# A change to a kernel

A Trainium2 kernel in raw Bass. Each change is traced through the code before it is run; then its result is given, and at the end why.

## The inputs

From the reference program:

~~~python
kernel_name = 'mk_rec_standalone_d1_rec_r8_4a066f'
_drawn_inputs = setup_inputs
def setup_inputs(seed: int=0):
    np.random.seed(seed)
    _w = jnp.asarray
    def _rec_inputs():
        import jax
        import jax.numpy as jnp
        _rk = jax.random.key(seed)
        r_x = -0.000292821 + 1.00034 * jax.random.normal(jax.random.fold_in(_rk, 1), (2048, 1024), jnp.float32)
        r_user_indices = jax.random.randint(jax.random.fold_in(_rk, 2), (2048,), 1, 9999, jnp.int32)
        r_item_indices = jax.random.randint(jax.random.fold_in(_rk, 3), (2048,), 2, 9994, jnp.int32)
        return (r_x, r_user_indices, r_item_indices)
    r_x, r_user_indices, r_item_indices = _rec_inputs()
    def _L0_rec_setup():
        import jax, jax.numpy as jnp
        import numpy as np
        IN_F = 1024
        OUT_F = 1024
        R = 16
        NUM_USERS = 1250
        NUM_ITEMS = 1250
        BATCH = 512
        SCALING = 32.0 / 16.0
        key = jax.random.key(seed)
        ks = jax.random.split(key, 9)
        return {'x': jax.random.normal(ks[0], (BATCH, IN_F), dtype=jnp.float32), 'user_indices': jax.random.randint(ks[1], (BATCH,), 0, NUM_USERS, dtype=jnp.int32), 'item_indices': jax.random.randint(ks[2], (BATCH,), 0, NUM_ITEMS, dtype=jnp.int32), 'W_base': jax.random.normal(ks[3], (OUT_F, IN_F), dtype=jnp.float32) * 0.02, 'b_base': jax.random.normal(ks[4], (OUT_F,), dtype=jnp.float32) * 0.02, 'A': jax.random.normal(ks[5], (R, IN_F), dtype=jnp.float32) * 0.02, 'B_user': jax.random.normal(ks[6], (NUM_USERS, OUT_F, R), dtype=jnp.float32) * 0.02, 'B_item': jax.random.normal(ks[7], (NUM_ITEMS, OUT_F, R), dtype=jnp.float32) * 0.02, 'W_common': jax.random.normal(ks[8], (OUT_F, R), dtype=jnp.float32) * 0.02}
    _L0_rec_all = _L0_rec_setup()
    _L0_rec_in = {k: v for k, v in _L0_rec_all.items() if k in ('W_base', 'b_base', 'A', 'B_user', 'B_item', 'W_common')}
    del _L0_rec_all
    return {'r_x': r_x, 'r_user_indices': r_user_indices, 'r_item_indices': r_item_indices, 'L0_rec_W_base': _L0_rec_in['W_base'], 'L0_rec_b_base': _L0_rec_in['b_base'], 'L0_rec_A': _L0_rec_in['A'], 'L0_rec_B_user': _L0_rec_in['B_user'], 'L0_rec_B_item': _L0_rec_in['B_item'], 'L0_rec_W_common': _L0_rec_in['W_common']}
def setup_inputs(seed=0):
    import zlib
    import numpy as np
    out = dict(_drawn_inputs(seed))
    spreads = {}
    factors = {}
    for name, (base, spread) in spreads.items():
        noise = np.random.default_rng([zlib.crc32(name.encode()), seed]).standard_normal(out[name].shape)
        drawn = base * np.exp(spread * noise) if base else spread * noise
        out[name] = jnp.asarray(drawn.astype(out[name].dtype))
    for name, factor in factors.items():
        out[name] = (out[name] * factor).astype(out[name].dtype)
    return out
~~~

## The kernel

This version passes the check below. Parts that the changes do not touch are left out, as marked.

~~~python
from contextlib import ExitStack
import concourse.bass as bass
from concourse import mybir
P = 128
BATCH, IN_F, OUT_F, R = 2048, 1024, 1024, 16
ROWS = 1250
TABLES = 2
KC = IN_F // P
BANK = 512
HALVES = OUT_F // BANK
TILES = BATCH // P
COLS = TILES * TABLES
UT = 2
UNITS = TILES // UT
US = UT * P
RING = 4
LOW_RING = 2
AFTER = 4
SPREAD = 6
FIRST = ((0, 1), (1, 2), (2, 4), (4, 6), (6, 8))
PIECES = 2
ORDER = (0, 1, 2, 3, 4, 5, 7, 6)
WIDE = 6
SETS = 6
SINGLE = 4
BROUGHT = 4
HALVED = 5
SETC = 6
ACC_OF = (0, 1, 2, 0, 1)
ACCS = 3
HALF = P // TABLES
ADDS = SINGLE + TABLES
GROUPS = SETS + 1
RB = 2
CHUNKS = R // RB
CHUNK = RB * OUT_F
SLOTS = 4
TABLE_CHUNKS = TABLES * ROWS * CHUNKS
ABSENT = float(1 << 19)
INFO = 2 + 2 * R
MAINS = 3
BLOCKS = 8
LEFT = 32
BIAS_LO, BIAS_HI = R, R + 1
NLT = UT * P + P
TURNS_A = ("at0", "at1", "lt0", "at2", "lt1", "lt2", "at3", "lt3", "at4", "lt4", "at5", "lt5", "at6", "lt6", "at7", "lt7")
TURNS_B = ("rank", "rows0", "rows1", "a0", "a1", "a2", "ent0", "ent1", "a3", "a4", "rows2", "a5", "ent2", "ent3", "a6",
           "ent4", "a7", "ent5")
ROWS_FIRST = 3
def cols_of(s):
    if s < SINGLE:
        return [((s // TABLES) * WIDE + j, s % TABLES) for j in range(WIDE)]
    t0 = (SINGLE // TABLES) * WIDE + (s - SINGLE) * UT
    if s == BROUGHT:
        return [(t0 + j // TABLES, j % TABLES) for j in range(UT * TABLES)]
    return [(t0 + j % UT, j // UT) for j in range(UT * TABLES)]
def tile_at(n):
    return ORDER[n // UT] * UT + n % UT
def turn_of(t):
    return ORDER.index(t // UT) * UT + t % UT
def piece_of(u, h):
    n = KC // PIECES
    return FIRST[h] if u == 0 else (h * n, (h + 1) * n)
def last_piece(u):
    return (len(FIRST) if u == 0 else PIECES) - 1
def low_pieces(u, h):
    return h + 1 if u == 0 else len(FIRST) + (u - 1) * PIECES + h + 1
def high_pieces(u, h):
    return low_pieces(u, h) - 1
def rec_kernel(nc, idx, x_t, w_t, a_t, bias, common_t, table, out):
    f32, f32r, i32, bf16 = mybir.dt.float32, mybir.dt.float32r, mybir.dt.int32, mybir.dt.bfloat16
    ALU, ACT, AX = mybir.AluOpType, mybir.ActivationFunctionType, mybir.AxisListType
    table_chunks = table.rearrange("n (c k) -> (n c) k", c=CHUNKS)
    ctx = ExitStack()
    with ctx:
        def sb(name, shape, dt=f32):
            return ctx.enter_context(nc.sbuf_tensor(name, shape, dt))
        def two(name, shape):
            size = 4
            for n in shape[1:]:
                size *= n
            at, _ = nc.bump_sbuf(size)
            return (nc.alloc_sbuf_tensor_at(name + "_raw", shape, f32, offset=at),
                    nc.alloc_sbuf_tensor_at(name, shape, f32r, offset=at))
        def pb(name, shape):
            return ctx.enter_context(nc.psum_tensor(name, shape, f32))
        def sem(name):
            return ctx.enter_context(nc.semaphore(name))
        x_raw, x_lo = two("x_lo", [P, RING, KC, US])
        w_raw, w_lo = two("w_lo", [P, KC, OUT_F])
        x_hi_raw, x_hi = two("x_hi", [P, RING, KC, US])
        acc = sb("acc", [P, ACCS, OUT_F])
        w_hi = sb("w_hi", [P, KC, OUT_F], f32r)
        sums = [acc[:, i, :] for i in ACC_OF] + [x_raw[:, AFTER % RING, KC // 2:KC, :].rearrange("p k b -> p (k b)")]
        done_x = [x_hi_raw[:, (AFTER + j) % RING, :, :].rearrange("p k b -> p (k b)") for j in range(UT)]
        brought_sums = [[done_x[j][:, tab * OUT_F:(tab + 1) * OUT_F] for tab in range(TABLES)] for j in range(UT)]
        set_sums = nc.dram_tensor("set_sums", (P, OUT_F), f32).ap()
        rows = sb("rows", [P, SLOTS, CHUNK])
        a_hl = sb("a_hl", [P, KC, 2 * R], f32r)
        out_sb = sb("out_sb", [P, 2, OUT_F])
        last_raw = out_sb[:, 0, :]
        left_raw = out_sb[:, 1, 0:BANK]
        last_w = sb("last_w", [P, OUT_F], f32r)
        left_w = sb("left_w", [P, BANK], f32r)
        at_sb = sb("at_sb", [2 * R, US])
# ... lines 106 to 116 left out
        last_mask = sb("last_mask", [P, COLS])
        in_set = sb("in_set", [P, GROUPS, SETC], bf16)
        out_set = sb("out_set", [P, GROUPS, SETC])
        position = sb("position", [P, GROUPS, SETC])
        place = sb("place", [P, GROUPS, SETC])
        far_off = sb("far_off", [P, TABLES, UT])
        total = sb("total", [P, GROUPS])
        info = sb("info", [P, TILES, TABLES, INFO], f32r)
        sample = sb("sample", [P, TILES])
        count = sb("count", [P, US], bf16)
        ident = sb("ident", [P, P])
        chunk_no = sb("chunk_no", [P, CHUNKS])
        minus = sb("minus", [P, 1])
        onehot = sb("onehot", [P, 2, SETC, P], f32r)
        fetch = sb("fetch", [P, SETS, CHUNKS], i32)
        to_row = sb("to_row", [P, ADDS], i32)
        back = sb("back", [P, UT * TABLES], i32)
        a_entry = sb("a_entry", [P, SETS, R])
        ones_f = rows[:, 0, 0:P]
        spare = rows[:, 3, 0:GROUPS * SETC].rearrange("p (s j) -> p s j", j=SETC)
        ones = rows[:, 2, 0:P // 2].bitcast(bf16)
        below = rows[:, 2, P // 2:P].bitcast(bf16)
        a_raw = rows[:, 1, 0:KC * R].rearrange("p (k r) -> p k r", r=R)
        longest = sb("longest", [P, 1])
        longest_i = sb("longest_i", [P, 1], i32)
        over_small = x_raw[:, (AFTER + 1) % RING, 1, :]
        over_set = over_small[:, 0:GROUPS * SETC].rearrange("p (s j) -> p s j", j=SETC)
        over = over_small[:, 64:64 + COLS]
        over_chunk = over_small[:, 96:96 + COLS]
        over_fetch_all = x_raw[:, (AFTER + 1) % RING, 0, :].bitcast(i32).rearrange("p (c k) -> p c k", k=CHUNKS)
        over_fetch = sb("over_fetch", [P, TABLES, CHUNKS], i32)
        over_a = over_small[:, 128:128 + TABLES * R].rearrange("p (b r) -> p b r", r=R)
        main_ps = [pb(f"main_ps{i}", [P, OUT_F]) for i in range(MAINS)]
        ps_a = pb("ps_a", [P, BANK])
        ps_b = pb("ps_b", [P, BANK])
# ... lines 152 to 166 left out
        brought = [sem(f"brought{j}") for j in range(UT)]
        ones_made, consts_ready, cleared = sem("ones_made"), sem("consts_ready"), sem("cleared")
        CONSTS = 9
        bf_ones_made = sem("bf_ones_made")
        x_hi_done, w_hi_done, a_hi_done, shared_hi = sem("x_hi_done"), sem("w_hi_done"), sem("a_hi_done"), sem("shared_hi")
        x_lo_done, w_lo_done, a_lo_done, shared_lo = sem("x_lo_done"), sem("w_lo_done"), sem("a_lo_done"), sem("shared_lo")
        common_spread, evacuated = sem("common_spread"), sem("evacuated")
        bank_a_filled, bank_a_taken = sem("bank_a_filled"), sem("bank_a_taken")
# ... lines 175 to 177 left out
        fetch_ready, back_ready = sem("fetch_ready"), sem("back_ready")
        rows_used, done_x_cleared, longest_ready = sem("rows_used"), sem("done_x_cleared"), sem("longest_ready")
        tile_done = sem("tile_done")
        over_ready, over_used = sem("over_ready"), sem("over_used")
        over_gathered = [sem(f"over_gathered{i}") for i in range(2)]
        over_stored, over_cleared, over_turn = sem("over_stored"), sem("over_cleared"), sem("over_turn")
        def x_piece(buf, u, h):
            k0, k1 = piece_of(u, h)
            return buf[:, u % RING, k0:k1, :]
        def turn_a(name):
            return TURNS_A.index(name)
        def turn_b(name):
            return TURNS_B.index(name)
        def stored_by(t):
            return 16 * (t // 2 + 1)
# ... lines 193 to 195 left out
        def _(sp):
            def load_x(u, h):
                if u >= RING:
                    sp.wait_ge(tile_done, UT * (u - RING + 1))
                k0, k1 = piece_of(u, h)
                at, n = (u * KC + k0) * US, (k1 - k0) * US
                done = x0_loaded[h] if u == 0 else x_loaded[u % RING][h]
                sp.dma_start(x_piece(x_raw, u, h), x_t[:, at:at + n].rearrange("p (k b) -> p k b", b=US)).then_inc(done, 16)
            def load_w(k):
                sp.dma_start(w_raw[:, k, :], w_t[:, k, :]).then_inc(w_loaded[k], 16)
            def store(n):
                t = tile_at(n)
                sp.wait_ge(evacuated, n + 1)
                sp.dma_start(out[t * P:(t + 1) * P, :], out_sb[:, n % 2, :]).then_inc(stored[n % 2], 16)
# ... lines 210 to 227 left out
            for block_no, rows_of in enumerate((0, 0, 1, 1, 2, 2, 0, 1)):
# ... lines 229 to 231 left out
                else:
                    sp.dma_start(to, table[(rows_of + 1) * ROWS - 1, :].rearrange("(r o) -> r o", r=R)).then_inc(last_loaded, 16)
            sp.wait_ge(cleared, 1)
            for q in range(UT * HALVES):
                o = slice(q % HALVES * BANK, (q % HALVES + 1) * BANK)
                sp.dma_start(left_raw[q * LEFT:q * LEFT + R, :], common_t[:, o]).then_inc(left_loaded, 16)
                for bias_row in (BIAS_LO, BIAS_HI):
# ... lines 239 to 257 left out
            t = tile_at(n)
            for half in range(HALVES):
                o = slice(half * BANK, (half + 1) * BANK)
                sp.wait_ge(evacuated, n + 1 + half)
# ... lines 262 to 266 left out
        def _(pool):
# ... lines 268 to 276 left out
                      allow_small_or_imprecise_dtypes=True).then_inc(consts_ready, 1)
            pool.iota(sample[:, :], pattern=[[P, TILES]], base=0, channel_multiplier=1,
                      allow_small_or_imprecise_dtypes=True).then_inc(consts_ready, 1)
            pool.iota(count[:, :], pattern=[[1, US]], base=1, channel_multiplier=0,
                      allow_small_or_imprecise_dtypes=True).then_inc(consts_ready, 1)
            pool.iota(chunk_no[:, :], pattern=[[1, CHUNKS]], base=0, channel_multiplier=0,
                      allow_small_or_imprecise_dtypes=True).then_inc(consts_ready, 1)
            pool.affine_select(out=ident[:, :], in_=ones_f, compare_op=ALU.is_equal, fill=0.0, base=0,
                               pattern=[[1, P]], channel_multiplier=-1).then_inc(consts_ready, 1)
            pool.memset(left_raw, 0.0).then_inc(cleared, 1)
            pool.memset(left[:, :, :, :], 0.0).then_inc(cleared, 1)
            pool.memset(minus[:, :], 0.0).then_inc(cleared, 1)
            pool.wait_ge(cleared, 3)
            for bias_row in (BIAS_LO, BIAS_HI):
                pool.memset(left[:, :, :, bias_row:bias_row + 1], 1.0).then_inc(cleared, 1)
            pool.wait_ge(cleared, 5)
            for q in range(UT * HALVES):
                pool.memset(minus[q * LEFT:q * LEFT + BIAS_HI, :], -1.0).then_inc(cleared, 1)
            def gather(s, chunks):
                pool.wait_ge(fetch_ready, s + 1)
                for c in chunks:
                    n = s * CHUNKS + c
                    if n >= SLOTS:
                        pool.wait_ge(rows_used, n - SLOTS + 1)
                    pool.indirect_dma_start(
                        out=rows[:, n % SLOTS, :], out_offset=None, in_=table_chunks,
                        in_offset=bass.IndirectOffsetOnAxis(ap=fetch[:, s, c:c + 1], axis=0),
                        bounds_check=TABLE_CHUNKS - 1, oob_is_err=False).then_inc(gathered[n % SLOTS], 16)
            def add_to_out(s):
                pool.wait_ge(rows_used, (s + 1) * CHUNKS)
                pool.wait_ge(bank_b_taken, turn_b(f"rows{s}" if s < ROWS_FIRST else f"ent{s}") + 1)
                n = turn_of(cols_of(s)[-1][0])
                pool.wait_ge(stored[n % 2], stored_by(n))
                pool.wait_ge(stored[(n - 1) % 2], stored_by(n - 1))
                first = s if s < SINGLE else SINGLE
                for half in range(TABLES if s == HALVED else 1):
                    p = slice(half * HALF, (half + 1) * HALF) if s == HALVED else slice(0, P)
                    if first + half:
                        pool.wait_ge(added, 16 * (first + half))
                    pool.indirect_dma_start(
                        out=out, out_offset=bass.IndirectOffsetOnAxis(ap=to_row[0:p.stop - p.start, first + half:first + half + 1], axis=0),
                        in_=sums[s][p, :], in_offset=None, compute_op=ALU.add).then_inc(added, 16)
            def clear_done_x(j):
                pool.wait_ge(tile_done, UT * (AFTER + j + 1))
                pool.memset(done_x[j], 0.0).then_inc(done_x_cleared, 1)
            def bring_back():
                pool.wait_ge(set_written, 16)
                pool.wait_ge(back_ready, 1)
                pool.wait_ge(done_x_cleared, UT)
                for j in range(UT):
                    for tab in range(TABLES):
                        at = j * TABLES + tab
                        pool.indirect_dma_start(
                            out=brought_sums[j][tab], out_offset=None, in_=set_sums,
                            in_offset=bass.IndirectOffsetOnAxis(ap=back[:, at:at + 1], axis=0),
                            bounds_check=P - 1, oob_is_err=False).then_inc(brought[j], 16)
            pool.wait_ge(w_loaded[KC - 1], 16)
            gather(0, range(0, CHUNKS))
            gather(1, range(0, CHUNKS))
            gather(2, range(0, 5))
            add_to_out(0)
            gather(2, range(5, CHUNKS))
            add_to_out(1)
            gather(3, range(0, CHUNKS))
            gather(4, range(0, CHUNKS))
            gather(5, range(0, 4))
            clear_done_x(0)
            gather(5, range(4, 5))
            add_to_out(2)
            clear_done_x(1)
            gather(5, range(5, CHUNKS))
            add_to_out(3)
            bring_back()
            add_to_out(5)
            last_chunk = pool.to_reg(TABLE_CHUNKS - 1)
            pool.wait_ge(longest_ready, 1)
            with pool.If(pool.value_load(longest_i[0:1, 0:1], min_val=0, max_val=SETC * P) > P):
                pool.wait_ge(added, 16 * ADDS)
                for i in range(2):
                    pool.wait_ge(stored[i], stores[i])
                pool.sem_inc(over_turn, 1)
                with pool.Fori(0, TILES) as t:
                    pool.wait_ge(over_ready, t + 1)
                    pool.sem_inc(over_cleared, 1)
                    for n in range(TABLES * CHUNKS):
# ... lines 362 to 364 left out
                        pool.indirect_dma_start(
                            out=rows[:, n % 2, :], out_offset=None, in_=table_chunks,
                            in_offset=bass.IndirectOffsetOnAxis(
                                ap=over_fetch[:, n // CHUNKS, n % CHUNKS:n % CHUNKS + 1], axis=0),
                            bounds_check=last_chunk, oob_is_err=False).then_inc(over_gathered[n % 2], 16)
                    pool.wait_ge(over_used, (t + 1) * (TABLES * CHUNKS))
                    pool.sem_inc(over_cleared, 1)
# ... lines 372 to 375 left out
        def _(act):
            def make_x_hi(u, h):
                if u == 0:
                    act.wait_ge(x0_loaded[h], 16)
                else:
                    act.wait_ge(x_loaded[u % RING][h], 16 * (u // RING + (u % RING > 0)))
                act.activation(x_piece(x_hi, u, h), x_piece(x_raw, u, h), ACT.Copy).then_inc(x_hi_done, 1)
            def make_first_w_hi(half, loaded):
                o = slice(half * BANK, (half + 1) * BANK)
                act.wait_ge(loaded, 16)
                act.activation(w_hi[:, 0, o], w_raw[:, 0, o], ACT.Copy).then_inc(w_hi_done, 1)
            def make_w_hi(k):
                act.wait_ge(w_loaded[k], 16)
                act.activation(w_hi[:, k, :], w_raw[:, k, :], ACT.Copy).then_inc(w_hi_done, 1)
            def copy_at(u):
                act.wait_ge(bank_a_filled, turn_a(f"at{u}") + 1)
                if u >= 1:
                    act.wait_ge(bank_b_filled, turn_b(f"a{u - 1}") + 1)
                act.activation(at_sb[:, :], at_ps, ACT.Copy).then_inc(bank_a_taken, 1)
            def spread_a(u):
                act.wait_ge(a_split_ready, 2 * (u + 1))
                if u == 0:
                    act.wait_ge(cleared, 5)
                if u >= 1:
                    act.wait_ge(bank_a_filled, turn_a(f"lt{u - 1}") + 1)
                split = a_split[:, u % 2, :, :].bitcast(f32)
                act.activation(low[:, :, 4 * R:6 * R], split, ACT.Copy).then_inc(common_spread, 1)
                act.activation(left[:, :, :, 0:R], split[:, :, 0:R].unsqueeze(2).broadcast_to([P, UT, 2, R]),
                               ACT.Copy).then_inc(common_spread, 1)
            def copy_low(u):
                act.wait_ge(bank_a_filled, turn_a(f"lt{u}") + 1)
                act.activation(low_t[:, u % LOW_RING, :], low_ps, ACT.Copy).then_inc(bank_a_taken, 1)
            def evacuate(n):
                act.wait_ge(tile_done, n + 1)
                if n >= 2:
                    act.wait_ge(stored[n % 2], 16 * (n // 2))
                act.activation(out_sb[:, n % 2, :], main_ps[n % MAINS][:, :], ACT.Copy).then_inc(evacuated, 1)
            for half, loaded in enumerate((w_half_loaded, w_loaded[0])):
                o = slice(half * BANK, (half + 1) * BANK)
                act.dma_start(w_raw[:, 0, o], w_t[:, 0, o]).then_inc(loaded, 16)
            make_first_w_hi(0, w_half_loaded)
            make_first_w_hi(1, w_loaded[0])
            make_x_hi(0, 1)
            make_w_hi(1)
            make_x_hi(0, 2)
            make_w_hi(2)
            act.wait_ge(a_loaded, 16)
            act.activation(a_hl[:, :, 0:R], a_raw[:, :, :], ACT.Copy, scale=2.0).then_inc(a_hi_done, 1)
            make_w_hi(3)
            make_x_hi(0, 3)
# ... lines 426 to 434 left out
            copy_at(0)
            act.wait_ge(last_loaded, 16 * BLOCKS)
            act.activation(last_w[:, :], last_raw, ACT.Copy).then_inc(shared_hi, 1)
            act.wait_ge(left_loaded, 16 * 3 * UT * HALVES)
            act.activation(left_w[:, :], left_raw, ACT.Copy).then_inc(shared_hi, 1)
            spread_a(0)
            copy_at(1)
# ... lines 442 to 445 left out
            copy_at(2)
            act.wait_ge(shared_lo, 2)
            evacuate(0)
            evacuate(1)
# ... lines 450 to 473 left out
            copy_at(6)
            make_x_hi(7, 0)
            spread_a(6)
            evacuate(8)
            make_x_hi(7, 1)
            copy_low(6)
            evacuate(9)
            copy_at(7)
            spread_a(7)
            evacuate(10)
            copy_low(7)
            evacuate(11)
            evacuate(12)
            evacuate(13)
        @block.vector
        def _(dve):
            steps = [0]
            def link(ins):
                steps[0] += 1
                ins.then_inc(dve_step, 1)
                dve.wait_ge(dve_step, steps[0])
            def make_x_lo(u, h):
                if high_pieces(u, h):
                    dve.wait_ge(x_hi_done, high_pieces(u, h))
                else:
                    dve.wait_ge(x_first_hi, 1)
                dve.tensor_tensor(x_piece(x_lo, u, h), x_piece(x_raw, u, h), x_piece(x_hi, u, h).bitcast(f32),
                                  ALU.subtract).then_inc(x_lo_done, 1)
            def make_w_lo(k):
                dve.wait_ge(w_hi_done, k + 2)
                dve.tensor_tensor(w_lo[:, k, :], w_raw[:, k, :], w_hi[:, k, :].bitcast(f32),
                                  ALU.subtract).then_inc(w_lo_done, 1)
            def make_onehot(s):
                if s >= 2:
                    dve.wait_ge(bank_b_filled, turn_b(f"ent{s - 2}") + 1)
                groups, n = (TABLES, UT) if s == HALVED else (1, len(cols_of(s)))
                dve.tensor_tensor(onehot[:, s % 2, 0:groups * n, :].rearrange("p (g j) q -> p g j q", g=groups),
                                  count[:, 0:P].unsqueeze(1).unsqueeze(1).broadcast_to([P, groups, n, P]),
                                  place[:, s:s + groups, 0:n].unsqueeze(3).broadcast_to([P, groups, n, P]),
                                  ALU.is_equal).then_inc(onehot_ready, 1)
            def take_rows(s):
# ... lines 515 to 527 left out
            def take_rows_alone(s):
                dve.wait_ge(bank_b_filled, turn_b(f"rows{s}") + 1)
                take_rows(s).then_inc(bank_b_taken, 1)
            def take_entries(s):
                dve.wait_ge(bank_b_filled, turn_b(f"ent{s}") + 1)
                if s >= ROWS_FIRST:
                    take_rows(s)
                dve.tensor_reduce(a_entry[:, s, :], entry_ps[:, 2:INFO].rearrange("p (h r) -> p r h", h=2),
                                  axis=AX.X, op=ALU.add).then_inc(bank_b_taken, 1)
                dve.wait_ge(bank_b_taken, turn_b(f"ent{s}") + 1)
            def take_a(u):
                t0, t1 = UT * u, UT * (u + 1)
                dve.wait_ge(bank_b_filled, turn_b(f"a{u}") + 1)
                dve.tensor_reduce(a_all[:, t0:t1, :], a_ps.rearrange("p t (h r) -> p t r h", h=2), axis=AX.X,
                                  op=ALU.add).then_inc(bank_b_taken, 1)
                dve.wait_ge(bank_b_taken, turn_b(f"a{u}") + 1)
                if u >= 2:
                    dve.wait_ge(common_spread, 2 * (u - 1))
                split = a_split[:, u % 2, :, :]
                dve.tensor_copy(split[:, :, 0:R], a_all[:, t0:t1, :]).then_inc(a_split_ready, 1)
                dve.wait_ge(a_split_ready, 2 * u + 1)
                dve.tensor_tensor(split[:, :, R:2 * R], a_all[:, t0:t1, :], split[:, :, 0:R].bitcast(f32),
                                  ALU.subtract).then_inc(a_split_ready, 1)
                dve.wait_ge(a_split_ready, 2 * (u + 1))
                split = split.bitcast(f32)
                def both(mask, n):
                    mask = mask[:, t0 * TABLES:t1 * TABLES].rearrange("p (t b) -> p t b", b=TABLES)
                    return mask.unsqueeze(3).broadcast_to([P, UT, TABLES, n])
                dve.tensor_tensor(info[:, t0:t1, :, 2:INFO], split.unsqueeze(2).broadcast_to([P, UT, TABLES, 2 * R]),
                                  both(in_mask, 2 * R), ALU.mult).then_inc(info_ready, 1)
                if u >= 1:
                    dve.wait_ge(bank_a_filled, turn_a(f"lt{u - 1}") + 1)
                dve.tensor_tensor(low[:, :, 0:4 * R].rearrange("p t (b r) -> p t b r", b=TABLES),
                                  split.unsqueeze(2).broadcast_to([P, UT, TABLES, 2 * R]),
                                  both(last_mask, 2 * R), ALU.mult).then_inc(low_ready, 1)
                dve.tensor_tensor(low[:, :, 6 * R:8 * R].rearrange("p t (b r) -> p t b r", b=TABLES),
                                  split[:, :, 0:R].unsqueeze(2).broadcast_to([P, UT, TABLES, R]),
                                  both(last_mask, R), ALU.mult).then_inc(low_ready, 1)
            def multiply_rows(to, rows_r, a_r, start):
                if start:
                    return dve.tensor_scalar(to, rows_r, a_r, None, ALU.mult)
                return dve.scalar_tensor_tensor(to, rows_r, a_r, to, ALU.mult, ALU.add)
            def row_products(s, chunks):
                to = sums[s]
                for c in chunks:
                    n = s * CHUNKS + c
                    if c == 0 and ACCS <= s < SETS - 1:
                        dve.wait_ge(added, 16 * (s - ACCS + 1))
                    elif c == 0 and s == SETS - 1:
                        dve.wait_ge(tile_done, UT * (AFTER + 1))
                    dve.wait_ge(gathered[n % SLOTS], 16 * (n // SLOTS + 1))
                    for j in range(RB):
                        r = c * RB + j
                        ins = multiply_rows(to, rows[:, n % SLOTS, j * OUT_F:(j + 1) * OUT_F], a_entry[:, s, r:r + 1], r == 0)
                        if j < RB - 1:
                            link(ins)
                    ins.then_inc(rows_used, 1)
                    dve.wait_ge(rows_used, n + 1)
            def sum_brought(j):
                dve.wait_ge(brought[j], 16 * TABLES)
                link(dve.tensor_tensor(brought_sums[j][0], brought_sums[j][0], brought_sums[j][1], ALU.add))
            def evacuate_with_sums(n, o, turn):
                dve.wait_ge(tile_done, turn + 1)
                dve.wait_ge(evacuated, turn)
                dve.wait_ge(stored[n % 2], 16 * (n // 2))
                dve.tensor_tensor(out_sb[:, n % 2, o], main_ps[n % MAINS][:, o], brought_sums[n % UT][0][:, o],
                                  ALU.add).then_inc(evacuated, 1)
# ... lines 595 to 621 left out
            dve.scalar_tensor_tensor(info[:, :, :, 1].rearrange("p t b -> p (t b)"), last_mask[:, :], ABSENT, row_at[:, :],
                                     ALU.mult, ALU.add)
            dve.tensor_copy(info[:, :, :, 0], sample[:, :].unsqueeze(2).broadcast_to([P, TILES, TABLES]))
            dve.wait_ge(in_set_ready, 4)
            link(dve.tensor_scalar(out_set[:, :, :], in_set[:, :, :], -1.0, 1.0, ALU.mult, ALU.add))
            dve.wait_ge(bank_b_filled, turn_b("rank") + 1)
            rank, in_all = rank_ps[:, :, 0:SETC], rank_ps[:, :, SETC]
            link(dve.scalar_tensor_tensor(spare[:, :, :], rank, -2.0, position[:, :, :], ALU.mult, ALU.add))
            link(dve.tensor_tensor(spare[:, :, :], spare[:, :, :], in_all.unsqueeze(2).broadcast_to([P, GROUPS, SETC]), ALU.add))
            link(dve.tensor_tensor(spare[:, :, :], spare[:, :, :], out_set[:, :, :], ALU.mult))
            dve.tensor_copy(total[:, :], in_all)
# ... lines 633 to 644 left out
            make_w_lo(6)
            make_x_lo(1, 1)
            make_onehot(1)
            make_x_lo(2, 0)
            make_x_lo(2, 1)
            make_w_lo(7)
            take_rows_alone(1)
            take_a(0)
            dve.wait_ge(shared_hi, 1)
            dve.tensor_tensor(last_w[6 * R:8 * R, :], last_raw[6 * R:8 * R, :], last_w[6 * R:8 * R, :].bitcast(f32),
                              ALU.subtract).then_inc(shared_lo, 1)
            dve.wait_ge(shared_hi, 2)
            dve.wait_ge(cleared, 9)
            dve.scalar_tensor_tensor(left_w[:, :], left_w[:, :].bitcast(f32), minus[:, 0:1], left_raw,
                                     ALU.mult, ALU.add).then_inc(shared_lo, 1)
            take_a(1)
            make_x_lo(3, 0)
            make_x_lo(3, 1)
            take_a(2)
            take_entries(0)
            row_products(0, range(0, 2))
            take_entries(1)
            row_products(0, range(2, 4))
            make_x_lo(4, 0)
            row_products(0, range(4, 5))
            make_x_lo(4, 1)
            row_products(0, range(5, 6))
            take_a(3)
            row_products(0, range(6, 7))
            make_onehot(2)
            halved = place[:, HALVED:GROUPS, 0:UT]
# ... lines 676 to 679 left out
            dve.tensor_scalar(back[:, :], place[:, BROUGHT, 0:UT * TABLES], -1.0, None, ALU.add).then_inc(back_ready, 1)
            row_products(0, range(7, CHUNKS))
            row_products(1, range(0, 3))
            take_a(4)
            row_products(1, range(3, 4))
            make_x_lo(5, 0)
            make_x_lo(5, 1)
            row_products(1, range(4, 5))
            take_rows_alone(2)
            make_onehot(3)
            row_products(1, range(5, 7))
            take_a(5)
            row_products(1, range(7, CHUNKS))
            take_entries(2)
            row_products(2, range(0, 3))
            take_entries(3)
            row_products(2, range(3, 4))
            make_x_lo(6, 0)
            row_products(2, range(4, 6))
            make_onehot(4)
            row_products(2, range(6, 7))
            make_x_lo(6, 1)
            row_products(2, range(7, CHUNKS))
            row_products(3, range(0, 2))
            take_a(6)
            row_products(3, range(2, 4))
            take_entries(4)
            row_products(3, range(4, 5))
            make_x_lo(7, 0)
            row_products(3, range(5, 6))
            make_onehot(5)
            row_products(3, range(6, 7))
            make_x_lo(7, 1)
            row_products(3, range(7, CHUNKS))
            row_products(4, range(0, 3))
            take_a(7)
            row_products(4, range(3, 5))
            take_entries(5)
            row_products(4, range(5, CHUNKS))
            row_products(5, range(0, CHUNKS))
            link(dve.tensor_reduce(longest[:, :], total[:, :], axis=AX.X, op=ALU.max))
            dve.tensor_copy(longest_i[:, :], longest[:, :]).then_inc(longest_ready, 1)
            sum_brought(0)
            evacuate_with_sums(TILES - 2, slice(0, OUT_F), TILES - 2)
            sum_brought(1)
            for half in range(HALVES):
                evacuate_with_sums(TILES - 1, slice(half * BANK, (half + 1) * BANK), TILES - 1 + half)
            dve.wait_ge(longest_ready, 1)
            with dve.If(dve.value_load(longest_i[0:1, 0:1], min_val=0, max_val=SETC * P) > P):
                dve.wait_ge(tile_done, UT * (AFTER + 2))
                link(dve.tensor_scalar(over_set, place[:, :, :], float(P), None, ALU.is_gt))
                link(dve.tensor_tensor(over_set, over_set, in_set[:, :, :], ALU.mult))
# ... lines 732 to 740 left out
                link(dve.tensor_tensor(over_fetch_all[:, :, :],
                                       over_chunk.unsqueeze(2).broadcast_to([P, COLS, CHUNKS]),
                                       chunk_no[:, :].unsqueeze(1).broadcast_to([P, COLS, CHUNKS]), ALU.add))
                with dve.Fori(0, TILES) as t:
                    before = steps[0]
                    per_turn = TABLES + TABLES * (R - CHUNKS)
                    def turn_link(ins, n):
                        ins.then_inc(dve_step, 1)
                        dve.wait_ge(dve_step, t * per_turn + (before + n))
# ... lines 750 to 769 left out
        def _(pe):
            def wait_x_lo(u):
                pe.wait_ge(x_lo_done, low_pieces(u, last_piece(u)))
            def my_bank_a(name):
                if turn_a(name):
                    pe.wait_ge(bank_a_taken, turn_a(name))
            def my_bank_b(name):
                if turn_b(name):
                    pe.wait_ge(bank_b_taken, turn_b(name))
            def keep_busy(times):
                for _ in range(times):
                    pe.matmul(main(2, 0)[:, 0:P], ones, ones, start=True, stop=True)
            def rank_samples():
                pe.wait_ge(consts_ready, CONSTS)
                pe.wait_ge(in_set_ready, 4)
                for d in range(SETC, 0, -1):
                    pe.matmul(rank_ps[:, :, d:SETC + 1], ones, in_set[:, :, 0:SETC + 1 - d], start=(d == SETC),
                              stop=False, skip_group_check=True)
                pe.matmul(rank_ps[:, :, 0:SETC], below, in_set[:, :, :], start=False, stop=True,
                          skip_group_check=True).then_inc(bank_b_filled, 1)
            def rank_a(u):
                wait_x_lo(u)
                my_bank_a(f"at{u}")
                for k in range(KC):
                    pe.matmul(at_ps, a_hl[:, k, :], x_hi[:, u % RING, k, :], start=(k == 0), stop=False)
                    done = pe.matmul(at_ps[0:R, :], a_hl[:, k, 0:R], x_lo[:, u % RING, k, :], start=False,
                                     stop=(k == KC - 1))
                done.then_inc(bank_a_filled, 1)
            def turn_at(u):
                pe.wait_ge(bank_a_taken, turn_a(f"at{u}") + 1)
                my_bank_b(f"a{u}")
                for j in range(UT):
                    done = pe.transpose(a_ps[:, j, :], at_sb[:, j * P:(j + 1) * P], ident[0:2 * R, 0:2 * R])
                done.then_inc(bank_b_filled, 1)
            def pack(s, name, lo, hi):
                pe.wait_ge(onehot_ready, s + 1)
                my_bank_b(name)
                for c, (t, tab) in enumerate(cols_of(s)):
                    done = pe.matmul(entry_ps[:, lo:hi], onehot[:, s % 2, c, :], info[:, t, tab, lo:hi], start=(c == 0),
                                     stop=(c == len(cols_of(s)) - 1))
                done.then_inc(bank_b_filled, 1)
            def pack_rows(s):
                pack(s, f"rows{s}", 0, 2)
            def pack_entries(s):
                pe.wait_ge(info_ready, cols_of(s)[-1][0] // UT + 1)
                if s == HALVED:
                    pe.wait_ge(onehot_ready, s + 1)
                    my_bank_b(f"ent{s}")
                    for c in range(UT, UT * TABLES):
                        t, tab = cols_of(s)[c]
                        pe.matmul(second_ps, onehot[:, s % 2, c, HALF:P], info[:, t, tab, 0:2], start=(c == UT),
                                  stop=(c == UT * TABLES - 1))
                pack(s, f"ent{s}", 2 if s < ROWS_FIRST else 0, INFO)
            def turn_low(u):
                pe.wait_ge(low_ready, 2 * (u + 1))
                pe.wait_ge(common_spread, 2 * (u + 1))
                my_bank_a(f"lt{u}")
                for j in range(UT):
                    pe.transpose(low_ps[:, j * P:(j + 1) * P], low[:, j, :], ident[:, :])
                done = pe.transpose(low_ps[:, UT * P:NLT], left[:, :, :, :].rearrange("p t c r -> p (t c r)"),
                                    ident[:, :])
                done.then_inc(bank_a_filled, 1)
            def main(t, half):
                return main_ps[t % MAINS][:, half * BANK:(half + 1) * BANK]
            def base_step(t, half, k, start=False, stop=False):
                u, j = ORDER[t // UT], t % UT
                x, o = slice(j * P, (j + 1) * P), slice(half * BANK, (half + 1) * BANK)
                to = main(t, half)
                pe.matmul(to, x_hi[:, u % RING, k, x], w_hi[:, k, o], start=start, stop=False)
                pe.matmul(to, x_hi[:, u % RING, k, x], w_lo[:, k, o], start=False, stop=False)
                return pe.matmul(to, x_lo[:, u % RING, k, x], w_hi[:, k, o], start=False, stop=stop)
            def base(t, ks, start=False, halves=range(HALVES), stop=True):
                if 0 in ks:
                    wait_x_lo(ORDER[t // UT])
                    if t >= MAINS:
                        pe.wait_ge(evacuated, t - MAINS + 1)
                for k in ks:
                    for half in halves:
                        done = base_step(t, half, k, start and k == 0, stop and k == KC - 1)
                return done
            def first_tiles(k):
                h = [k0 <= k < k1 for k0, k1 in FIRST].index(True)
                o = [slice(half * BANK, (half + 1) * BANK) for half in range(HALVES)]
                x = [slice(j * P, (j + 1) * P) for j in range(UT)]
                if h:
                    pe.wait_ge(x_hi_done, high_pieces(0, h))
                else:
                    pe.wait_ge(x_first_hi, 1)
                for half in range(HALVES):
                    if k == 0 or half == 0:
                        pe.wait_ge(w_hi_done, k + half + 1 if k == 0 else k + 2)
                    for t in range(UT):
                        pe.matmul(main(t, half), x_hi[:, 0, k, x[t]], w_hi[:, k, o[half]], start=(k == 0), stop=False)
                pe.wait_ge(x_lo_done, low_pieces(0, h))
                for t in range(UT):
                    for half in range(HALVES):
                        pe.matmul(main(t, half), x_lo[:, 0, k, x[t]], w_hi[:, k, o[half]], start=False, stop=False)
                pe.wait_ge(w_lo_done, k + 1)
                for t in range(UT):
                    for half in range(HALVES):
                        pe.matmul(main(t, half), x_hi[:, 0, k, x[t]], w_lo[:, k, o[half]], start=False, stop=False)
            def left_of(u, starts, stop=False):
                pe.wait_ge(shared_lo, 2)
                low_of = ORDER[u]
                pe.wait_ge(bank_a_taken, turn_a(f"lt{low_of}") + 1)
                for j in range(UT):
                    if UT * u + j >= MAINS:
                        pe.wait_ge(evacuated, UT * u + j - MAINS + 1)
                for j in range(UT):
                    for half in range(HALVES):
                        q = slice((j * HALVES + half) * LEFT, (j * HALVES + half + 1) * LEFT)
                        pe.matmul(main(UT * u + j, half), low_t[q, low_of % LOW_RING, UT * P:NLT], left_w[q, :],
                                  start=starts[j], stop=stop)
            def last_of(t, stop=False):
                u, j = ORDER[t // UT], t % UT
                for half in range(HALVES):
                    done = pe.matmul(main(t, half), low_t[:, u % LOW_RING, j * P:(j + 1) * P],
                                     last_w[:, half * BANK:(half + 1) * BANK], start=False, stop=stop)
                return done
            pe.wait_ge(bf_ones_made, 1)
            keep_busy(30)
            for k in range(3):
                first_tiles(k)
            rank_samples()
            first_tiles(3)
            first_tiles(4)
            pack_rows(0)
            first_tiles(5)
            pe.wait_ge(a_lo_done, 1)
            rank_a(0)
            pack_rows(1)
            first_tiles(6)
            turn_at(0)
            rank_a(1)
            first_tiles(7)
            turn_at(1)
            turn_low(0)
            base(2, range(0, 1), start=True)
            rank_a(2)
            left_of(0, (False, False))
            last_of(0, stop=True).then_inc(tile_done, 1)
            last_of(1, stop=True).then_inc(tile_done, 1)
            turn_at(2)
            turn_low(1)
            base(2, range(1, 3))
            pack_entries(0)
            base(2, range(3, 4))
            turn_low(2)
            base(2, range(4, 5))
            pack_entries(1)
            base(2, range(5, KC), stop=False)
            left_of(1, (False, True))
            last_of(2, stop=True).then_inc(tile_done, 1)
            last_of(3)
            base(3, range(0, 2))
            rank_a(3)
            base(3, range(2, 4))
            turn_at(3)
            base(3, range(4, KC)).then_inc(tile_done, 1)
            for u in range(2, UNITS):
                t0, t1 = UT * u, UT * u + 1
                if u == 3:
                    pack_entries(2)
                left_of(u, (True, True))
                last_of(t0)
                last_of(t1)
                base(t0, range(0, 1))
                if u == 2:
                    turn_low(3)
                    base(t0, range(1, 3))
                    rank_a(4)
                    base(t0, range(3, 5))
                    turn_at(4)
                    base(t0, range(5, KC)).then_inc(tile_done, 1)
                elif u == 3:
                    base(t0, range(1, 3))
                    turn_low(5)
                    base(t0, range(3, 5))
                    pack_entries(3)
                    base(t0, range(5, KC)).then_inc(tile_done, 1)
                elif u in (4, 5):
                    base(t0, range(1, 2))
                    rank_a(u + 2)
                    base(t0, range(2, 5))
                    turn_at(u + 2)
                    base(t0, range(5, KC)).then_inc(tile_done, 1)
                else:
                    base(t0, range(1, KC)).then_inc(tile_done, 1)
                if u == 2:
                    base(t1, range(0, 2))
                    turn_low(4)
                    pack_rows(2)
                    base(t1, range(2, 4))
                    rank_a(5)
                    base(t1, range(4, 6))
                    turn_at(5)
                    base(t1, range(6, KC)).then_inc(tile_done, 1)
                elif u == 3:
                    base(t1, range(0, KC)).then_inc(tile_done, 1)
                elif u in (4, 5):
                    base(t1, range(0, 2))
                    pack_entries(u)
                    base(t1, range(2, 6))
                    turn_low(u + 2)
                    base(t1, range(6, KC)).then_inc(tile_done, 1)
                elif u == 6:
                    base(t1, range(0, KC)).then_inc(tile_done, 1)
                else:
                    for half in range(HALVES):
                        base(t1, range(0, KC), halves=range(half, half + 1)).then_inc(tile_done, 1)
def kernel(**inputs):
    import numpy as np
# ... lines 982 to 987 left out
    arrays = {
        "idx": idx.transpose(1, 0, 2).reshape(P, COLS),
        "x_t": x.reshape(P, UNITS * KC * US),
        "w_t": a["L0_rec_W_base"].reshape(OUT_F, KC, P).transpose(2, 1, 0),
        "a_t": a["L0_rec_A"].reshape(R, KC, P).transpose(2, 1, 0),
        "bias": a["L0_rec_b_base"].reshape(1, OUT_F),
        "common_t": a["L0_rec_W_common"].T,
        "table": tables.reshape(TABLES * ROWS, R * OUT_F),
    }
    arrays = {k: np.ascontiguousarray(v) for k, v in arrays.items()}
    nc = bacc.Bacc("TRN2", target_bir_lowering=False, num_devices=1)
    args = [nc.dram_tensor(k, v.shape, mybir.dt.from_np(v.dtype), kind="ExternalInput").ap() for k, v in arrays.items()]
    args.append(nc.dram_tensor("out", (BATCH, OUT_F), mybir.dt.float32, kind="ExternalOutput").ap())
# ... lines 1001 to 1003 left out
~~~

## The check

Each version is built for the chip and then run in the instruction-level simulator with its race detector on. The run must end, and the outputs must be finite and agree with the reference within bounds. A version can fail by a data race, a semaphore race, a deadlock, NaN or inf, wrong values, a read of memory that it has not written, or a refusal by the build. The simulator fills memory that was never written with NaN and refuses most reads of bytes that still belong to an earlier tile. The race detector takes semaphore waits and drains, with what follows from them, as order. Queue order serves between TensorE's matmuls and transposes, except in the row-tile case below; on another engine it does not order a compute instruction's write after an earlier compute instruction's read, whatever the distance. It also counts as data races, when nothing orders them, two engines on one PSUM bank and 32-partition quadrant, reads included; two matmuls from different row tiles of one tiling mode into one bank and quadrant; and two Pool instructions in which different Q7 cores both read or both write the same 16 partitions, the cores being counted from each operand's start partition. A wait on an engine's compute instruction covers its earlier compute instructions. Most reads of SBUF or PSUM bytes last written under another tensor's name are refused, padding included.

## Change 1, to the kernel above

~~~diff
--- before.py
+++ after.py
@@ -126,7 +126,7 @@
         count = sb("count", [P, US], bf16)
         ident = sb("ident", [P, P])
         chunk_no = sb("chunk_no", [P, CHUNKS])
-        minus = sb("minus", [P, 1])
+        minus, zero = sb("minus", [P, 1]), sb("zero", [P, 1])
         onehot = sb("onehot", [P, 2, SETC, P], f32r)
         fetch = sb("fetch", [P, SETS, CHUNKS], i32)
         to_row = sb("to_row", [P, ADDS], i32)
@@ -286,10 +286,11 @@
             pool.memset(left_raw, 0.0).then_inc(cleared, 1)
             pool.memset(left[:, :, :, :], 0.0).then_inc(cleared, 1)
             pool.memset(minus[:, :], 0.0).then_inc(cleared, 1)
-            pool.wait_ge(cleared, 3)
+            pool.memset(zero[:, :], 0.0).then_inc(cleared, 1)
+            pool.wait_ge(cleared, 4)
             for bias_row in (BIAS_LO, BIAS_HI):
                 pool.memset(left[:, :, :, bias_row:bias_row + 1], 1.0).then_inc(cleared, 1)
-            pool.wait_ge(cleared, 5)
+            pool.wait_ge(cleared, 6)
             for q in range(UT * HALVES):
                 pool.memset(minus[q * LEFT:q * LEFT + BIAS_HI, :], -1.0).then_inc(cleared, 1)
             def gather(s, chunks):
@@ -316,9 +317,6 @@
                     pool.indirect_dma_start(
                         out=out, out_offset=bass.IndirectOffsetOnAxis(ap=to_row[0:p.stop - p.start, first + half:first + half + 1], axis=0),
                         in_=sums[s][p, :], in_offset=None, compute_op=ALU.add).then_inc(added, 16)
-            def clear_done_x(j):
-                pool.wait_ge(tile_done, UT * (AFTER + j + 1))
-                pool.memset(done_x[j], 0.0).then_inc(done_x_cleared, 1)
             def bring_back():
                 pool.wait_ge(set_written, 16)
                 pool.wait_ge(back_ready, 1)
@@ -336,14 +334,12 @@
             gather(2, range(0, 5))
             add_to_out(0)
             gather(2, range(5, CHUNKS))
+            gather(3, range(0, 2))
             add_to_out(1)
-            gather(3, range(0, CHUNKS))
+            gather(3, range(2, CHUNKS))
             gather(4, range(0, CHUNKS))
-            gather(5, range(0, 4))
-            clear_done_x(0)
-            gather(5, range(4, 5))
+            gather(5, range(0, 5))
             add_to_out(2)
-            clear_done_x(1)
             gather(5, range(5, CHUNKS))
             add_to_out(3)
             bring_back()
@@ -395,7 +391,7 @@
             def spread_a(u):
                 act.wait_ge(a_split_ready, 2 * (u + 1))
                 if u == 0:
-                    act.wait_ge(cleared, 5)
+                    act.wait_ge(cleared, 6)
                 if u >= 1:
                     act.wait_ge(bank_a_filled, turn_a(f"lt{u - 1}") + 1)
                 split = a_split[:, u % 2, :, :].bitcast(f32)
@@ -410,6 +406,10 @@
                 if n >= 2:
                     act.wait_ge(stored[n % 2], 16 * (n // 2))
                 act.activation(out_sb[:, n % 2, :], main_ps[n % MAINS][:, :], ACT.Copy).then_inc(evacuated, 1)
+            def clear_done_x(j):
+                act.wait_ge(cleared, 4)
+                act.wait_ge(tile_done, UT * (AFTER + j + 1))
+                act.activation(done_x[j], zero[:, 0:1].broadcast_to([P, TABLES * OUT_F]), ACT.Copy).then_inc(done_x_cleared, 1)
             for half, loaded in enumerate((w_half_loaded, w_loaded[0])):
                 o = slice(half * BANK, (half + 1) * BANK)
                 act.dma_start(w_raw[:, 0, o], w_t[:, 0, o]).then_inc(loaded, 16)
@@ -483,6 +483,8 @@
             evacuate(10)
             copy_low(7)
             evacuate(11)
+            for j in range(UT):
+                clear_done_x(j)
             evacuate(12)
             evacuate(13)
         @block.vector
@@ -654,7 +656,7 @@
             dve.tensor_tensor(last_w[6 * R:8 * R, :], last_raw[6 * R:8 * R, :], last_w[6 * R:8 * R, :].bitcast(f32),
                               ALU.subtract).then_inc(shared_lo, 1)
             dve.wait_ge(shared_hi, 2)
-            dve.wait_ge(cleared, 9)
+            dve.wait_ge(cleared, 10)
             dve.scalar_tensor_tensor(left_w[:, :], left_w[:, :].bitcast(f32), minus[:, 0:1], left_raw,
                                      ALU.mult, ALU.add).then_inc(shared_lo, 1)
             take_a(1)
@@ -697,9 +699,8 @@
             make_x_lo(6, 0)
             row_products(2, range(4, 6))
             make_onehot(4)
-            row_products(2, range(6, 7))
+            row_products(2, range(6, CHUNKS))
             make_x_lo(6, 1)
-            row_products(2, range(7, CHUNKS))
             row_products(3, range(0, 2))
             take_a(6)
             row_products(3, range(2, 4))
@@ -860,10 +861,15 @@
                         pe.wait_ge(w_hi_done, k + half + 1 if k == 0 else k + 2)
                     for t in range(UT):
                         pe.matmul(main(t, half), x_hi[:, 0, k, x[t]], w_hi[:, k, o[half]], start=(k == 0), stop=False)
-                pe.wait_ge(x_lo_done, low_pieces(0, h))
-                for t in range(UT):
-                    for half in range(HALVES):
-                        pe.matmul(main(t, half), x_lo[:, 0, k, x[t]], w_hi[:, k, o[half]], start=False, stop=False)
+                    if k == 0:
+                        pe.wait_ge(x_lo_done, low_pieces(0, h))
+                        for t in range(UT):
+                            pe.matmul(main(t, half), x_lo[:, 0, k, x[t]], w_hi[:, k, o[half]], start=False, stop=False)
+                if k:
+                    pe.wait_ge(x_lo_done, low_pieces(0, h))
+                    for t in range(UT):
+                        for half in range(HALVES):
+                            pe.matmul(main(t, half), x_lo[:, 0, k, x[t]], w_hi[:, k, o[half]], start=False, stop=False)
                 pe.wait_ge(w_lo_done, k + 1)
                 for t in range(UT):
                     for half in range(HALVES):
@@ -887,7 +893,7 @@
                                      last_w[:, half * BANK:(half + 1) * BANK], start=False, stop=stop)
                 return done
             pe.wait_ge(bf_ones_made, 1)
-            keep_busy(30)
+            keep_busy(40)
             for k in range(3):
                 first_tiles(k)
             rank_samples()
@@ -911,9 +917,9 @@
             last_of(1, stop=True).then_inc(tile_done, 1)
             turn_at(2)
             turn_low(1)
-            base(2, range(1, 3))
+            base(2, range(1, 2))
             pack_entries(0)
-            base(2, range(3, 4))
+            base(2, range(2, 4))
             turn_low(2)
             base(2, range(4, 5))
             pack_entries(1)
@@ -948,9 +954,9 @@
                     pack_entries(3)
                     base(t0, range(5, KC)).then_inc(tile_done, 1)
                 elif u in (4, 5):
-                    base(t0, range(1, 2))
+                    base(t0, range(1, 3))
                     rank_a(u + 2)
-                    base(t0, range(2, 5))
+                    base(t0, range(3, 5))
                     turn_at(u + 2)
                     base(t0, range(5, KC)).then_inc(tile_done, 1)
                 else:
~~~

### Trace

1. Hunks in order.
 - `zero`, a new [P, 1] SBUF tensor of 4 bytes.
 - Pool: a fourth memset on `cleared`; its waits 3 and 5 become 4 and 6.
 - Pool `clear_done_x` removed; `gather(3, range(0, 2))` now precedes `add_to_out(1)`; `gather(5, ...)` regrouped.
 - ACT: `spread_a` waits for `cleared` 6; a new ACT `clear_done_x(j)` writes `done_x[j]` after `evacuate(11)` and increments `done_x_cleared`.
 - DVE: `cleared` 9 becomes 10; chunk 7 of set 2 moves ahead of `make_x_lo(6, 1)`.
 - PE: `first_tiles(0)` runs its x_lo matmuls per half; `keep_busy(40)`; `pack_entries(0)` comes one k earlier; `rank_a(u + 2)` comes one k later.

2. Counts of `cleared`. The memsets of `left_raw`, `left`, `minus` and `zero` give 1 to 4. `pool.wait_ge(cleared, 4)` holds the two bias-row memsets, which give 5 and 6. `pool.wait_ge(cleared, 6)` holds four `minus` memsets, giving 7 to 10. ACT's 6 therefore means both bias rows are in, and DVE's 10 means all of `minus` is. SP's `cleared` 1 is for the first memset, still first. Only Pool increments it in printed lines. Could ACT's 4 be met without `zero`? No: nothing beyond the four memsets can increment before Pool's own wait for 4. Unprinted waits on `cleared`, if any, cannot be judged.

3. Space. The printed SBUF tensors sum to about 205.6 thousand bytes. Lines 106 to 116 hold more (`low`, `left`, `low_t`, `a_split`, `a_all`, masks), so the total cannot be formed. About 208 KiB, 212,992 bytes, is usable, so room is thin, but the growth is 4 bytes, or a small alignment unit. No refusal can be derived.

4. Legality of the new ACT instruction. `done_x[j]` is `x_hi_raw[:, (AFTER + j) % RING, :, :]`, 8 * 256 = 2048 f32 per partition; `zero[:, 0:1].broadcast_to([P, TABLES * OUT_F])` is also 2048. Both are SBUF f32 on 128 partitions, and a source may have step 0 in a free dimension. ScalarE reads and writes SBUF. `zero` was written on all partitions under its own name.

5. Who else touches those bytes? Slots 0 and 1 hold units 4 and 5. `tile_done` 10 for j = 0 and 12 for j = 1 mean that positions 0 to 4 and 0 to 5 of `ORDER` are finished; those positions are units 0 to 5 in sequence. PE's reads of `x_hi` for unit 4 in `rank_a(4)` and `base` precede tile_done 10 on the PE queue, and likewise unit 5 for 12. DVE's `make_x_lo(4, ...)` reads precede PE's wait on `x_lo_done`. ACT's own `make_x_hi` writes are ordered by x_hi_done to DVE to PE to tile_done. Units 6 and 7 use slots 2 and 3. No later unit uses `x_hi` slots 0 and 1.

6. What happened to the waits of the removed Pool block? Pool lost `tile_done` 10 and 12. `bring_back` has `pool.wait_ge(done_x_cleared, UT)`, and ACT's two increments come after its tile_done waits, so the DMAs into `brought_sums` follow the clears and PE's reads transitively. The clear and the DMA use the name `x_hi_raw`, and so do DVE's reads. `add_to_out(2)` and `add_to_out(3)` carry their own `rows_used`, `stored` and `added` waits. `gather(5, range(4, 5))` is n = 44 and waits for rows_used 41, which is row_products(5) chunk 0, itself behind `tile_done` 10.

7. Could ACT now block? At `evacuate(11)` it has already waited for tile_done 12, so both clears run at once. They delay `evacuate(12)`, which needs tile_done 13 and `stored[0]` 96. PE's tile 15 needs evacuated 13, tile 14 needs 12, and `left_of(7, ...)` needs 13 at most; ACT supplies 14. DVE's `evacuate_with_sums(14, ...)` needs evacuated 14 and `brought[0]`, and `bring_back` precedes `add_to_out(5)` on Pool. The dependencies all run one way.

8. Pool's moved gathers. `gather(3, range(0, 2))` is n = 24 and 25, slots 0 and 1, waiting rows_used 21 and 22: row_products(2) chunks 4 and 5, the last readers of those slots. It also waits fetch_ready 4, from set 3's rows; `take_entries(3)` calls `take_rows(3)` on DVE before those chunks. (take_rows' body is unprinted.) Does DVE need `added` from add_to_out(1) to get there? `ACCS <= s < SETS - 1` makes only s = 3 (added 16) and s = 4 (added 32) wait. Set 2 does not, so Pool reaches `add_to_out(1)`, and set 4 gets its 32 later. Gather n = 26 waits rows_used 23, chunk 6 of set 2. Each slot semaphore has one gather in flight, because its predecessor was consumed. No cycle forms.

9. DVE's move. Chunk 7 of set 2 is n = 23, in `gather(2, range(5, CHUNKS))`, waiting rows_used 20. That group sits behind `add_to_out(0)`, whose stores end with tile 5 (`turn_of(5)` = 5). Chunk 6, which already preceded `make_x_lo(6, 1)`, is behind the same point, so chunk 7 adds only rows_used 20, DVE's own chunk 3. `make_x_lo(6, 1)` is first needed by `rank_a(6)` at u = 4, that is tiles 8 and later, so tile 5 does not wait on it. `link` counts keep their order and totals.

10. `first_tiles(0)`. At half 0 PE waits w_hi_done 1, starts main(0, 0) and main(1, 0), waits x_lo_done 1 and adds x_lo by w_hi half 0 into the same two banks. At half 1 it waits w_hi_done 2 and starts the second banks. `main_ps` is two banks wide, so the Trainium skill's rule that a first matmul clears the whole 2 KiB bank's bits does not reach half 0's sums. For k >= 1 `if k:` runs all four x_lo matmuls once; none is doubled or lost. Could the earlier x_lo wait stall? DVE's first piece needs `x_first_hi`, whose producer is unprinted; but the old code also waited for that piece before any later PE increment, and ACT's half-1 `w_hi` needs only its load. So no cycle is added.

11. Remaining PE moves. `keep_busy(40)` repeats a self-contained start/stop matmul into main 2; `base(2, range(0, 1), start=True)` resets that bank later. Its reads of `ones` in rows slot 2 remain before `rank_samples`, on whose result the fetches depend. `base(2, ...)` covers 0, 1, 2 to 3, 4, 5 to 7; for u in (4, 5) it covers 0, 1 to 2, 3 to 4, 5 to 7. The moved segments contain no wait (no k = 0) and no increment, so `pack_entries(0)` and `rank_a` meet the same conditions. `ps_a` and `ps_b` are other banks than main's.

12. Weighing. No suspicion survives in the printed lines. The riskiest new access is ACT's write over `x_hi` slots 0 and 1, closed by `act.wait_ge(tile_done, UT * (AFTER + j + 1))` before it and `pool.wait_ge(done_x_cleared, UT)` after it. What remains open is an unseen count of `cleared` and the unsummed SBUF total. The forecast is that the version passes.

Verdict before the run: it passes the check (chance of passing: 90 in 100).

### Result

The version passed the check. It also gave the right result on a Trainium2 chip.

## Why change 1 passed

A near version failed with a data race:

~~~text
RaceCondition: Serialization hazard (Pool instruction with Q7 core 0 writing SBUF partitions 32-47 then Pool instruction with Q7 core 2 writing SBUF partitions 32-47): the earlier instruction is Pool instruction #23 and engine Pool is only synchronized with Pool instructions through #21 when the current instruction issues; two Q7 cores both reading, or both writing, the same 16 SBUF partitions at the same time can corrupt data and hang the Pool engine (seen on trn2 hardware). Make the Pool engine wait for the earlier instruction's completion before it issues the current one.
Earlier instruction:
[cut]
~~~

From that version to this one:

~~~diff
--- before.py
+++ after.py
@@ -287,11 +287,11 @@
             pool.memset(left[:, :, :, :], 0.0).then_inc(cleared, 1)
             pool.memset(minus[:, :], 0.0).then_inc(cleared, 1)
-            pool.wait_ge(cleared, 3)
+            pool.memset(zero[:, :], 0.0).then_inc(cleared, 1)
+            pool.wait_ge(cleared, 4)
             for bias_row in (BIAS_LO, BIAS_HI):
                 pool.memset(left[:, :, :, bias_row:bias_row + 1], 1.0).then_inc(cleared, 1)
-            pool.wait_ge(cleared, 5)
+            pool.wait_ge(cleared, 6)
             for q in range(UT * HALVES):
                 pool.memset(minus[q * LEFT:q * LEFT + BIAS_HI, :], -1.0).then_inc(cleared, 1)
-            pool.memset(zero[:, :], 0.0).then_inc(cleared, 1)
             def gather(s, chunks):
                 pool.wait_ge(fetch_ready, s + 1)
@@ -392,5 +392,5 @@
                 act.wait_ge(a_split_ready, 2 * (u + 1))
                 if u == 0:
-                    act.wait_ge(cleared, 5)
+                    act.wait_ge(cleared, 6)
                 if u >= 1:
                     act.wait_ge(bank_a_filled, turn_a(f"lt{u - 1}") + 1)
@@ -408,5 +408,5 @@
                 act.activation(out_sb[:, n % 2, :], main_ps[n % MAINS][:, :], ACT.Copy).then_inc(evacuated, 1)
             def clear_done_x(j):
-                act.wait_ge(cleared, 10)
+                act.wait_ge(cleared, 4)
                 act.wait_ge(tile_done, UT * (AFTER + j + 1))
                 act.activation(done_x[j], zero[:, 0:1].broadcast_to([P, TABLES * OUT_F]), ACT.Copy).then_inc(done_x_cleared, 1)
~~~

The place most easily broken is where Pool clears `zero`. The deciding rule comes from the check and the message: two Pool instructions in which different Q7 cores write the same 16 partitions need a wait between them, cores being counted from the operand's start partition.

Here `pool.memset(zero[:, :], 0.0)` stands beside three other memsets that start at partition 0, so core k meets only its own partitions. The `minus` loop starts at partitions 0, 32, 64 and 96, 17 partitions each, so it changes the map: at start 32, core 0 writes 32-47. `pool.wait_ge(cleared, 6)` puts all six earlier memsets, `zero` included, before it. The four loop pieces share no block of 16.

The near version cleared `zero` right after that loop with no wait. Its message has core 0, then core 2, on 32-47: likely the `minus` piece at start 32 (#23), then `zero` at start 0. "Only synchronized … through #21" fits the wait before the loop as the last one.

In the kernel before the change, the next printed Pool memset after the loop was in `clear_done_x`. Its `tile_done` wait followed DVE's `cleared` 9 through `shared_lo` and PE. That `tile_done` wait is now on ACT.

The trace in hindsight. Step 2 decided it: it counts `cleared` correctly, 4, 6 and 10, and so places `zero` before the `minus` loop. But it treats the wait for 6 only as a count. No step asks which Q7 core writes which partitions, and step 12 names ACT's write as the riskiest access, so the real hazard was passed by.

The slot, `rows_used`, `evacuated` and byte figures recount the same.

The pass settles step 3's unsummed SBUF total and step 2's unseen waits on `cleared`. Step 8 rested on the left-out body of `take_rows`, step 10 on the unprinted producer of `x_first_hi`; the pass bears both out.

To carry over. When a Pool memset is added or moved next to Pool memsets with another start partition, map the Q7 cores from each operand's start and find a completion wait between any two that put different cores on the same 16 partitions.
